# A change to a kernel

A Trainium2 kernel in raw Bass. Each change is traced through the code before it is run; then its result is given, and at the end why.

## The inputs

The reference program's inputs, by name, type and shape:

~~~text
x: float32 [4, 512, 512]
ctx_2048: float32 [4, 64, 512]
mask_BxS2_ik0: int32 [4, 64]
L0_xattn_Wq: float32 [512, 512]
L0_xattn_bq: float32 [512]
L0_xattn_Wk: float32 [512, 512]
L0_xattn_bk: float32 [512]
L0_xattn_Wv: float32 [512, 512]
L0_xattn_bv: float32 [512]
L0_xattn_Wo: float32 [512, 512]
L0_xattn_bo: float32 [512]
L0_xattn_ln_gamma: float32 [512]
L0_xattn_ln_beta: float32 [512]
L0_xattn_residual_scale: float32 []
L0_ffn_router_w: float32 [8, 512]
L0_ffn_down_w: float32 [8, 16, 512]
L0_ffn_up_w: float32 [8, 512, 16]
~~~

## The kernel

This version passes the check below. Parts that the changes do not touch are left out, as marked.

~~~python
from contextlib import ExitStack
import numpy as np
import concourse.bass as bass
from concourse import mybir
ALU = mybir.AluOpType
ACT = mybir.ActivationFunctionType
AX = mybir.AxisListType
F32 = mybir.dt.float32
F32R = mybir.dt.float32r
I32 = mybir.dt.int32
U8 = mybir.dt.uint8
P = 128
NH = 16
E = 8
EPS = 1e-5
RES_SCALE_MAX = 0.3
CLIP = 50.0
LIM = 10000.0
WARM = 22
WARM_MORE = 5
FLT_MAX = float(np.finfo(np.float32).max)
FLT_MIN = float(np.finfo(np.float32).tiny)
RING_R = (
# ... lines 24 to 27 left out
RING_T = (
    "h00 h01 h02 h03 h10 h11 h12 h13 h20 h21 h22 h23 n00 n01 n02 n03 h30 h31 h32 h33 n10 n11 n12 a00 n13 "
    "a01 n20 n21 n22 a10 a11 n23 a20 n30 n31 n32 n33 a21 a30 a31")
RING_V = (
    "m0 s00 s01 v00 v01 v02 v03 s10 v10 v11 s11 v12 v13 s20 f00 f01 f02 s21 v20 v21 v22 v23 f03 f10 f11 "
    "f12 s30 f13 s31 v30 v31 v32 v33 f20 f21 f22 f23 f30 f31 f32 f33")
class Ring:
    def __init__(self, banks, uses, apart={}):
        self.banks = banks
        self.apart = apart
        self.all = uses.split()
    def kind(self, use):
        return self.apart.get(use[0], "")
    def bank(self, use):
        return self.all.index(use) % self.banks
    def count(self, use, every=False):
        kinds = ("", "Q") if every else (self.kind(use),)
        return sum(self.kind(u) in kinds for u in self.all[:self.all.index(use) + 1])
    def freed(self, use):
        at = self.all.index(use) - self.banks
        return None if at < 0 else (self.kind(self.all[at]), self.count(self.all[at]))
def build(nc, x, ctx_t, mask_t, wq_t, bq, wk_t, bk, wv_t, bv, wo_t, bo, gamma, beta, rs, router_t, down_t, up_t, out):
    B, S, H = x.shape
    T = ctx_t.shape[1] // B
    HD = H // NH
    EI = up_t.shape[0]
    EXP_I = EI // E
    KC = H // P
    NT = S // P
    NP = NH // 2
    FW = EI + E
    SCALE = 1.0 / float(np.sqrt(HD))
    EXP_HI = float(np.exp(np.float64(CLIP)))
    EXP_LO = float(np.exp(np.float64(-CLIP)))
    ONE = 1.0 + 1e-8
    assert T * 2 == P and H % P == 0 and S == NT * P and HD == 32 and NT == 4 and EI == P
    ring_r = Ring(4, RING_R, apart={"S": "S", "U": "U", "Q": "Q", "K": "Q"})
# ... lines 65 to 67 left out
    with stack:
        def sb(name, shape, dt=F32):
            return stack.enter_context(nc.sbuf_tensor(name, shape, dt))
        def sem(name):
            return stack.enter_context(nc.semaphore(name))
        def split(name, shape):
            return sb(name + "_hi", shape, F32R), sb(name + "_lo", shape, F32R)
# ... lines 75 to 101 left out
        x1t_hi, x1t_lo = split("x1t", [P, NT, KC, P])
        hidden = sb("hidden", [P, NT * (EI + FW + EI)])
        hid_tanh = hidden[:, 0:NT * EI].rearrange("p (t n) -> p t n", t=NT)
        hid_lg = hidden[:, NT * EI:NT * (EI + FW)].rearrange("p (t n) -> p t n", t=NT)
        hid, lg = hid_lg[:, :, 0:EI], hid_lg[:, :, EI:FW]
        hid_out = hidden[:, NT * (EI + FW):]
        hidg = hid_out.rearrange("p (t n) -> p t n", t=NT)
        bv_bc, up_raw = hidden[:, 0:H], hidden[:, H:2 * H]
        ctx_lim = hidden[:, 0:KC * B * T].rearrange("p (k n) -> p k n", k=KC)
        hidt_hi, hidt_lo = split("hidt", [EI, NT, P])
        ident = sb("ident", [P, P])
        least = sb("least", [P, E, E])
        ones_k = sb("ones_k", [P, P], F32R)
        ones_f = sb("ones_f", [P, P])
        bo_raw = hid_out[0:33, :]
        bo_hl = sb("bo_hl", [P, H], F32R)
        bo_hi32 = hidt_hi[0:33, :, :].rearrange("p t n -> p (t n)")
        gamma_bc = sb("gamma_bc", [P, H])
        gamma_rs = gamma_bc
        beta_bc = sb("beta_bc", [P, H])
        bq_sb = sb("bq_sb", [P, KC])
        bk_sb = sb("bk_sb", [P, KC])
        rs_raw = sb("rs_raw", [P, 1])
        act_first = sb("act_first", [P, 1])
        rs_sb = sb("rs_sb", [P, 1])
        rs_sq = sb("rs_sq", [P, 1])
        mask_sb = sb("mask_sb", [P, B], I32)
        attend = sb("attend", [P, B])
        exp_max = sb("exp_max", [P, B])
# ... lines 131 to 140 left out
        n_sq = sb("n_sq", [P, NT])
        w_st = sb("w_st", [P, KC + 1, 6])
        w_mv = sb("w_mv", [P, KC + 1, 2])
        n_ve = sb("n_ve", [P, NT])
        n_rstd = sb("n_rstd", [P, NT])
# ... lines 146 to 156 left out
        def banks(name, n):
            return [stack.enter_context(nc.psum_tensor(f"{name}{i}", [P, 512], F32)) for i in range(n)]
        ps_r4 = stack.enter_context(nc.psum_tensor("ps_r", [P, 4 * 512], F32))
        ps_r = [ps_r4[:, 512 * k:512 * (k + 1)] for k in range(4)]
        ps_t, ps_v = banks("ps_t", 2), banks("ps_v", 2)
        x0_in, x0b_in, x1_in, x2_in, x3_in, ctx_in, wq_in, wk_in, wv_in, wo_in, ffn_in = [
            sem(n) for n in ("x0_in", "x0b_in", "x1_in", "x2_in", "x3_in", "ctx_in", "wq_in", "wk_in", "wv_in", "wo_in",
                             "ffn_in")]
        bqk_in, mask_in, rs_bo_in, bv_in, gamma_in, beta_in = [
            sem(n) for n in ("bqk_in", "mask_in", "rs_bo_in", "bv_in", "gamma_in", "beta_in")]
        stored = sem("stored")
        mm_full, mm_free, t_full, t_free = sem("mm_full"), sem("mm_free"), sem("t_full"), sem("t_free")
        s_full, v_full, v_free = sem("s_full"), sem("v_full"), sem("v_free")
        exp_ok = sem("exp_ok")
        u_full, u_free = sem("u_full"), sem("u_free")
        q_ok = sem("q_ok")
        mm_freed = {"": mm_free, "S": exp_ok, "U": u_free, "Q": q_ok}
        zeroed, ident_ok, half_ok, least_ok, ones_ok = (
            sem("zeroed"), sem("ident_ok"), sem("half_ok"), sem("least_ok"), sem("ones_ok"))
        bo_step, rs_step, mask_step = (
            sem("bo_step"), sem("rs_step"), sem("mask_step"))
        ctx_part, ctx_ok = sem("ctx_part"), sem("ctx_ok")
        wq_hi_ok, wq_lo_ok, wo_hi_ok, wo_lo_ok, ffn_hi_ok, ffn_lo_ok = [
            sem(n) for n in ("wq_hi_ok", "wq_lo_ok", "wo_hi_ok", "wo_lo_ok", "ffn_hi_ok", "ffn_lo_ok")]
        v_ok = sem("v_ok")
        ln_st_ok, ln_mv_ok, ln_ve_ok, ln_rstd_ok, hs_ok = (
            sem("ln_st_ok"), sem("ln_mv_ok"), sem("ln_ve_ok"), sem("ln_rstd_ok"), sem("hs_ok"))
        hst_hi_ok = sem("hst_hi_ok")
        probs_ok = sem("probs_ok")
        rz_out, spread_ok, sum_ones_ok = sem("rz_out"), sem("spread_ok"), sem("sum_ones_ok")
        attt_hi_ok, attt_lo_ok = sem("attt_hi_ok"), sem("attt_lo_ok")
        xb_ok = sem("xb_ok")
        average_ok = sem("average_ok")
        d_sq_ok, d_ve_ok, d_rstd_ok, x1_ok = sem("d_sq_ok"), sem("d_ve_ok"), sem("d_rstd_ok"), sem("x1_ok")
        n_sq_ok, n_ve_ok, n_rstd_ok, x1t_hi_ok = sem("n_sq_ok"), sem("n_ve_ok"), sem("n_rstd_ok"), sem("x1t_hi_ok")
        w_st_ok, w_mv_ok, wo_mid_ok, bo_mid_ok = sem("w_st_ok"), sem("w_mv_ok"), sem("wo_mid_ok"), sem("bo_mid_ok")
        tanh_ok, cross_ok, lmax_ok, lsub_ok, lexp_ok = (
            sem("tanh_ok"), sem("cross_ok"), sem("lmax_ok"), sem("lsub_ok"), sem("lexp_ok"))
        diff_ok, beats_ok, rank_ok, kept_ok, lsum_ok, lrec_ok, gate_ok, hid_ok, hidg_ok, hidt_hi_ok = [
            sem(n) for n in ("diff_ok", "beats_ok", "rank_ok", "kept_ok", "lsum_ok", "lrec_ok", "gate_ok",
                             "hid_ok", "hidg_ok", "hidt_hi_ok")]
        scratch = nc.dram_tensor("rz_scratch", [2, P, P], F32, kind="Internal").ap()
        block = stack.enter_context(nc.Block())
        def wide(w):
            return w.rearrange("(k p) n -> p k n", p=P)
        x_tiles = x.rearrange("b (t p) h -> p (b t) h", p=P)
        out_tiles = out.rearrange("b (t p) h -> p (b t) h", p=P)
        def rows(v, n):
            return v.rearrange("(a h) -> a h", a=1).broadcast_to([n, H])
        @block.sync
        def _(sp):
            sp.dma_start(xs[:, 0:2, :], x_tiles[:, 0:2, :]).then_inc(x0_in, 16)
            sp.dma_start(xs[:, 2:NT, :], x_tiles[:, 2:NT, :]).then_inc(x0b_in, 16)
            sp.dma_start(ctx_sb[:, :, :], wide(ctx_t)).then_inc(ctx_in, 16)
            sp.dma_start(wk[:, :, :], wide(wk_t)).then_inc(wk_in, 16)
            sp.dma_start(wq_raw[:, :, :], wide(wq_t)).then_inc(wq_in, 16)
            sp.dma_start(bk_sb[:, :], bk).then_inc(bqk_in, 16)
            sp.dma_start(bq_sb[:, :], bq).then_inc(bqk_in, 16)
            for half in range(2):
                sp.dma_start(mask_sb[half * T:(half + 1) * T, :], mask_t).then_inc(mask_in, 16)
            sp.dma_start(rs_raw[:, :], rs.broadcast_to([P, 1])).then_inc(rs_bo_in, 16)
            sp.dma_start(bo_raw[:, :], rows(bo, 33)).then_inc(rs_bo_in, 16)
            sp.dma_start(wv_raw[:, :, :], wide(wv_t)).then_inc(wv_in, 16)
            sp.dma_start(xs[:, NT:2 * NT, :], x_tiles[:, NT:2 * NT, :]).then_inc(x1_in, 16)
            sp.wait_ge(ctx_ok, 2)
            sp.dma_start(dr_raw[:, :, 0:EI], wide(down_t)).then_inc(ffn_in, 16)
            sp.dma_start(dr_raw[:, :, EI:FW], wide(router_t)).then_inc(ffn_in, 16)
            sp.dma_start(up_raw[:, :], up_t).then_inc(ffn_in, 16)
            sp.dma_start(bv_bc[:, :], rows(bv, P)).then_inc(bv_in, 16)
            sp.dma_start(gamma_bc[:, :], rows(gamma, P)).then_inc(gamma_in, 16)
            sp.dma_start(beta_bc[:, :], rows(beta, P)).then_inc(beta_in, 16)
            sp.dma_start(wo_raw[:, :, :], wide(wo_t)).then_inc(wo_in, 16)
            def load(b):
                if b == 2:
                    sp.wait_ge(mm_full, ring_r.count("V1", every=True))
                else:
                    sp.wait_ge(wo_lo_ok, KC)
                sp.dma_start(xs[:, b * NT:(b + 1) * NT, :], x_tiles[:, b * NT:(b + 1) * NT, :]
                             ).then_inc((x2_in, x3_in)[b - 2], 16)
            def spread(b, g):
                sp.wait_ge(v_free, ring_v.count(f"s{b}{g}"))
                if b:
                    sp.wait_ge(spread_ok, 64 * (2 * b + g - 1))
                sp.dma_start(scratch[g, :, :], rz[:, g, :]).then_inc(rz_out, 16)
                if b:
                    sp.wait_ge(attt_lo_ok, KC * (b - 1) + 2 * g + 2)
                sp.wait_ge(rz_out, 16 * (2 * b + g + 1))
                for i in range(4):
                    of_head = scratch[g, HD * i:HD * i + 2 * NT, :].rearrange("(a r) m -> a (r m)", a=1)
                    sp.dma_start(att[HD * i:HD * (i + 1), 2 * g:2 * g + 2, :].rearrange("p j n -> p (j n)"),
                                 of_head.broadcast_to([HD, 2 * S])).then_inc(spread_ok, 16)
            def store(b, t):
                sp.wait_ge(u_free, ring_r.count(f"U{b}{t}"))
                sp.dma_start(out_tiles[:, bass.ds(NT * b + t, 1), :],
                             xs[:, bass.ds(NT * b + t, 1), :]).then_inc(stored, 16)
# ... lines 252 to 268 left out
            store(1, 3)
            store(2, 0)
            store(2, 1)
            store(2, 2)
            store(2, 3)
            store(3, 0)
            store(3, 1)
            store(3, 2)
            store(3, 3)
            sp.wait_ge(stored, 16 * B * NT)
        @block.tensor
        def _(pe):
            def passes(dst, pairs, start=True, stop=True):
                n = len(pairs)
                for i, (w, m) in enumerate(pairs):
                    last = pe.matmul(dst, w, m, start=start and i == 0, stop=stop and i == n - 1)
                return last
            def three(hi_w, lo_w, hi_m, lo_m):
                return [(hi_w, hi_m), (hi_w, lo_m), (lo_w, hi_m)]
            def take(use):
                freed = ring_r.freed(use)
                if freed:
                    pe.wait_ge(mm_freed[freed[0]], freed[1])
                return ring_r.bank(use)
            def take_one(ring, use, free):
                freed = ring.freed(use)
                if freed:
                    pe.wait_ge(free, freed[1])
                return ring.bank(use)
            def transposes(use, src):
                bank = ps_t[take_one(ring_t, use, t_free)]
                for c in range(len(src)):
                    mmi = pe.transpose(bank[:, c * P:(c + 1) * P], src[c], ident[:, :])
                mmi.then_inc(t_full, 1)
            def chunks(buffer, t):
                return [buffer[:, t, c * P:(c + 1) * P] for c in range(KC)]
            def hs_transpose(b, t):
                pe.wait_ge(hs_ok, NT * b + t + 1)
                transposes(f"h{b}{t}", chunks(hs, t))
            def query(b, m):
                k = take(f"Q{b}{m}")
                if m == 0:
                    pe.wait_ge(t_free, ring_t.count(f"h{b}3"))
                pairs = []
                for c in range(KC):
                    cols = slice(m * P, (m + 1) * P)
                    pairs += three(wq_hi[:, c, cols], wq_lo[:, c, cols], hst_hi[:, :, c, :], hst_lo[:, :, c, :])
                passes(ps_r[k][:, :], pairs).then_inc(mm_full, 1)
            def keys(half):
                for m in range(KC):
                    bank = ps_r[ring_r.bank(f"K{m}")]
                    chunks_in = (2 * half, 2 * half + 1)
                    mmi = passes(bank[:, 0:B * T],
                                 [(wk[:, c, m * P:(m + 1) * P], ctx_clean[:, c, :]) for c in chunks_in],
                                 start=half == 0, stop=half == 1)
                    if half == 1:
                        mmi.then_inc(mm_full, 1)
            def values(j):
                k = take(f"V{j}")
                pe.wait_ge(wv_in, 16)
                passes(ps_r[k][:, :], [(ctx_clean[:, c, j * P:(j + 1) * P], wv_raw[:, c, :]) for c in range(KC)]
                       ).then_inc(mm_full, 1)
            def scores(b, r):
                pe.wait_ge(q_ok, ring_r.count(f"Q{b}{2 * r + 1}"))
                out = [ps_r[take(f"S{b}{4 * r + i}")] for i in range(4)]
                for j in range(2):
                    c = 2 * r + j
                    for i in range(4):
                        rows_in = slice(HD * i, HD * (i + 1))
                        mmi = pe.matmul(out[i][j * T:(j + 1) * T, :], k_sb[rows_in, c, b * T:(b + 1) * T],
                                        q_sb[rows_in, c, :], start=True, stop=True)
                        if j == 1 and i % 2 == 1:
                            mmi.then_inc(s_full, 1)
            def sums(b, g):
                k = take_one(ring_v, f"s{b}{g}", v_free)
                if b == 0:
                    pe.wait_ge(sum_ones_ok, 2 * NT)
                pe.wait_ge(probs_ok, KC * b + 2 * g + 2)
                for n in range(NT):
                    for i in range(4):
                        mmi = pe.matmul(ps_v[k][HD * i:HD * (i + 1), 0:P],
                                        sum_ones[:, n, :, :].rearrange("p a m -> p (a m)"),
                                        probs[:, 4 * g + i, n * P:(n + 1) * P], start=n == 0, stop=n == NT - 1)
                mmi.then_inc(v_full, 1)
            def weigh(b, g):
                bank = [ps_v[take_one(ring_v, f"v{b}{2 * g + j}", v_free)] for j in range(2)]
                if b == 0:
                    pe.wait_ge(mm_free, ring_r.count("V1"))
                for i in range(4):
                    for j in range(2):
                        rows_in = slice(T * j, T * (j + 1))
                        mmi = pe.matmul(bank[j][HD * i:HD * (i + 1), :], v_sb[rows_in, b, g, HD * i:HD * (i + 1)],
                                        probs[rows_in, 4 * g + i, :], start=True, stop=True)
                        if i == 3:
                            mmi.then_inc(v_full, 1)
            def project(b, t):
                if (b, t) == (0, 0):
                    pe.wait_ge(wo_hi_ok, KC)
                    pe.wait_ge(wo_lo_ok, KC)
                    pe.wait_ge(bo_step, 3)
                    pe.wait_ge(ones_ok, 1)
                pe.wait_ge(attt_lo_ok, KC * (b + 1))
                k = take(f"W{b}{t}")
                pairs = [(ones_k[:, :], bo_hl[:, :])]
                for c in range(KC):
                    pairs += three(attt_hi[:, t, c, :], attt_lo[:, t, c, :], wo_hi[:, c, :], wo_lo[:, c, :])
                passes(ps_r[k][:, :], pairs).then_inc(mm_full, 1)
            def x1_transpose(b, t):
                pe.wait_ge(x1_ok, NT * b + t + 1)
                transposes(f"n{b}{t}", chunks(xs, NT * b + t))
            def expert_means():
                k = take_one(ring_v, "m0", v_free)
                pe.wait_ge(average_ok, 1)
                pe.wait_ge(ffn_in, 48)
                passes(ps_v[k][:, 0:FW], [(average[:, :], dr_raw[:, c, :]) for c in range(KC)]).then_inc(v_full, 1)
            def down(b, t):
                if (b, t) == (0, 0):
                    pe.wait_ge(ffn_hi_ok, 2)
                    pe.wait_ge(ffn_lo_ok, 2)
# ... lines 388 to 390 left out
                for c in range(KC):
                    last = c == KC - 1
                    if last:
                        pe.matmul(cross, x1t_lo[:, t, c, :], dr_hi[:, c, :], start=False, stop=False)
                    mmi = pe.matmul(both, x1t_hi[:, t, c, :], dr_hl[:, c, :, :].rearrange("p a n -> p (a n)"),
                                    start=c == 0, stop=last)
                    if not last:
                        pe.matmul(cross, x1t_lo[:, t, c, :], dr_hi[:, c, :], start=False, stop=False)
                mmi.then_inc(v_full, 1)
            def hid_transpose(b, j):
                pe.wait_ge(hidg_ok, 2 * b + j + 1)
                transposes(f"a{b}{j}", [hidg[:, 2 * j + i, :] for i in range(2)])
            def up(b, t):
                if t % 2 == 0:
                    pe.wait_ge(t_free, ring_t.count(f"a{b}{t // 2}"))
                k = take(f"U{b}{t}")
                passes(ps_r[k][:, :], three(hidt_hi[:, t, :], hidt_lo[:, t, :], up_hi[:, :], up_lo[:, :])
                       ).then_inc(u_full, 1)
            pe.wait_ge(average_ok, 1)
            for _ in range(WARM):
                pe.matmul(ps_r[3][:, 0:P], average[:, :], average[:, :], start=True, stop=True)
            pe.wait_ge(ident_ok, 1)
            hs_transpose(0, 0)
            hs_transpose(0, 1)
# ... lines 415 to 553 left out
        def _(act):
            def hi(use, dst, done):
                act.wait_ge(t_full, ring_t.count(use))
                c = dst.shape[1]
                act.copy(dst, ps_t[ring_t.bank(use)][:, 0:c * P].rearrange("p (c n) -> p c n", c=c)
                         ).then_inc(done, 1)
            def hs_norm(b, t):
                if b == 0:
                    act.wait_ge(ln_rstd_ok, 3 * (t // 2) + 3)
                else:
                    act.wait_ge(ln_rstd_ok, 6 + 3 * b)
                    act.wait_ge(t_full, ring_t.count(f"h{b - 1}{t}"))
                if b == 3:
                    act.wait_ge(n_sq_ok, t + 1)
                tile = NT * b + t
                act.activation(hs[:, t, :], xs[:, bass.ds(tile, 1), :], ACT.Identity,
                               bias=ln_bias[:, bass.ds(tile, 1)], scale=ln_rstd[:, bass.ds(tile, 1)]
                               ).then_inc(hs_ok, 1)
            def query_out(b, m):
                act.wait_ge(mm_full, ring_r.count(f"Q{b}{m}", every=True))
                act.activation(q_sb[:, m, :], ps_r[ring_r.bank(f"Q{b}{m}")][:, :], ACT.Identity,
                               bias=bq_sb[:, m:m + 1]).then_inc(q_ok, 1)
            def key_out(m):
                act.wait_ge(mm_full, ring_r.count(f"K{m}", every=True))
                act.activation(k_sb[:, m, :], ps_r[ring_r.bank(f"K{m}")][:, 0:B * T], ACT.Identity,
                               bias=bk_sb[:, m:m + 1]).then_inc(q_ok, 1)
            def exp_scores(b, c):
                k = ring_r.bank(f"S{b}{2 * c}")
                act.wait_ge(s_full, KC * b + c + 1)
                act.activation(probs[:, 2 * c:2 * c + 2, :],
                               ps_r4[:, 512 * k:512 * (k + 2)].rearrange("p (c n) -> p c n", c=2), ACT.Exp, scale=SCALE
                               ).then_inc(exp_ok, 2)
            def hs_hi(b, t):
                hi(f"h{b}{t}", hst_hi[:, t, :, :], hst_hi_ok)
            def att_hi(b, c):
                act.wait_ge(v_free, ring_v.count(f"v{b}{c}"))
                act.copy(attt_hi[:, :, c, :], att[:, c, :].rearrange("p (t n) -> p t n", t=NT)).then_inc(attt_hi_ok, 1)
            def x1_hi(b, t):
                hi(f"n{b}{t}", x1t_hi[:, t, :, :], x1t_hi_ok)
            def hid_hi(b, j):
                hi(f"a{b}{j}", hidt_hi[:, 2 * j:2 * j + 2, :], hidt_hi_ok)
            def hidden_tanh(b, j):
                act.wait_ge(v_free, ring_v.count(f"f{b}{2 * j + 1}"))
                act.activation(hid_tanh[:, 2 * j:2 * j + 2, :], hid[:, 2 * j:2 * j + 2, :], ACT.Tanh, scale=0.5
                               ).then_inc(tanh_ok, 1)
            def exp_logits(b, j):
                act.wait_ge(lsub_ok, 2 * b + j + 1)
                act.activation(lexp[:, 2 * j:2 * j + 2, :], lsub[:, 2 * j:2 * j + 2, :], ACT.Exp).then_inc(lexp_ok, 1)
            def cross(b, t):
                act.wait_ge(v_full, ring_v.count(f"f{b}{t}"))
                act.wait_ge(n_rstd_ok, NT * b + t + 1)
                act.activation(hid_lg[:, t, :], ps_v[ring_v.bank(f"f{b}{t}")][:, FW:2 * FW], ACT.Identity,
                               scale=n_rstd[:, t:t + 1]).then_inc(cross_ok, 1)
            def projected_squares(b, t):
                n = NT * b + t + 1
                act.wait_ge(mm_full, ring_r.count(f"W{b}{t}", every=True))
                if b:
                    act.wait_ge(d_ve_ok, n - NT)
                    act.wait_ge(n_sq_ok, n - NT)
                act.activation(cen[:, t, :], ps_r[ring_r.bank(f"W{b}{t}")][:, :], ACT.Square,
                               accum_out=d_sq[:, t:t + 1]).then_inc(d_sq_ok, 1)
            def x1_squares(b, t):
                n = NT * b + t + 1
                act.wait_ge(x1_ok, n)
                if b:
                    act.wait_ge(n_ve_ok, n - NT)
                act.activation(cen[:, t, :], xs[:, bass.ds(NT * b + t, 1), :], ACT.Square, bias=n_sum[:, t:t + 1],
                               scale=-float(H), accum_out=n_sq[:, t:t + 1]).then_inc(n_sq_ok, 1)
            def up_high():
                act.wait_ge(ffn_in, 48)
                act.copy(up_hi[:, :], up_raw[:, :]).then_inc(ffn_hi_ok, 1)
            def experts_high():
                act.wait_ge(v_free, ring_v.count("m0"))
                act.copy(dr_hi[:, :, :], dr_raw[:, :, :]).then_inc(ffn_hi_ok, 1)
            def wo_high(c):
                act.wait_ge(wo_mid_ok, c + 1)
                act.copy(wo_hi[:, c, :], wo_raw[:, c, :]).then_inc(wo_hi_ok, 1)
            act.wait_ge(rs_step, 1)
            act.activation(act_first[:, :], act_first[:, :], ACT.Exp)
            for t in range(NT):
# ... lines 634 to 637 left out
            for c in range(KC):
                act.copy(wq_hi[:, c, :], wq_raw[:, c, :]).then_inc(wq_hi_ok, 1)
            hs_hi(0, 2)
            hs_hi(0, 3)
# ... lines 642 to 651 left out
            hs_norm(1, 2)
            hs_norm(1, 3)
            experts_high()
            query_out(0, 2)
            query_out(0, 3)
            hs_hi(1, 0)
            hs_hi(1, 1)
            exp_scores(0, 0)
            exp_scores(0, 1)
            hs_hi(1, 2)
            hs_hi(1, 3)
            exp_scores(0, 2)
            exp_scores(0, 3)
            query_out(1, 0)
            wo_high(0)
            wo_high(1)
            wo_high(2)
            wo_high(3)
            query_out(1, 1)
            att_hi(0, 0)
            exp_scores(1, 0)
            exp_scores(1, 1)
            hs_norm(2, 0)
            hs_norm(2, 1)
            hs_norm(2, 2)
            att_hi(0, 1)
            att_hi(0, 2)
            att_hi(0, 3)
            query_out(1, 2)
            query_out(1, 3)
            hs_hi(2, 0)
            exp_scores(1, 2)
            exp_scores(1, 3)
            projected_squares(0, 0)
            hs_hi(2, 1)
            hs_hi(2, 2)
            projected_squares(0, 1)
            hs_norm(2, 3)
            x1_squares(0, 0)
            x1_hi(0, 0)
            hs_hi(2, 3)
            hs_norm(3, 0)
            projected_squares(0, 2)
            projected_squares(0, 3)
            query_out(2, 0)
            query_out(2, 1)
            att_hi(1, 0)
            att_hi(1, 1)
            exp_scores(2, 0)
            exp_scores(2, 1)
            x1_hi(0, 1)
            x1_hi(0, 2)
            x1_hi(0, 3)
            query_out(2, 2)
            query_out(2, 3)
            att_hi(1, 2)
            hs_hi(3, 0)
            cross(0, 0)
            att_hi(1, 3)
            exp_scores(2, 2)
            exp_scores(2, 3)
            x1_squares(0, 1)
            hs_norm(3, 1)
            x1_squares(0, 2)
            hs_hi(3, 1)
            hs_norm(3, 2)
            cross(0, 1)
            hidden_tanh(0, 0)
            exp_logits(0, 0)
            cross(0, 2)
            x1_squares(0, 3)
            hs_hi(3, 2)
            hs_norm(3, 3)
            projected_squares(1, 0)
# ... lines 726 to 745 left out
            x1_squares(1, 3)
            x1_hi(1, 3)
            hid_hi(0, 0)
            att_hi(2, 2)
            att_hi(2, 3)
            query_out(3, 2)
            hid_hi(0, 1)
            query_out(3, 3)
            cross(1, 1)
            cross(1, 2)
            hidden_tanh(1, 0)
            exp_scores(3, 2)
            exp_logits(1, 0)
            exp_scores(3, 3)
            projected_squares(2, 0)
            cross(1, 3)
            hidden_tanh(1, 1)
            exp_logits(1, 1)
            x1_squares(2, 0)
            projected_squares(2, 1)
            x1_hi(2, 0)
            projected_squares(2, 2)
            projected_squares(2, 3)
            x1_squares(2, 1)
            x1_squares(2, 2)
            x1_hi(2, 1)
            x1_hi(2, 2)
            att_hi(3, 0)
            hid_hi(1, 0)
            att_hi(3, 1)
            cross(2, 0)
            att_hi(3, 2)
            att_hi(3, 3)
            x1_squares(2, 3)
            hid_hi(1, 1)
            cross(2, 1)
            cross(2, 2)
            x1_hi(2, 3)
            hidden_tanh(2, 0)
            exp_logits(2, 0)
            cross(2, 3)
            projected_squares(3, 0)
            projected_squares(3, 1)
            hidden_tanh(2, 1)
            exp_logits(2, 1)
            x1_squares(3, 0)
            x1_hi(3, 0)
            hid_hi(2, 0)
            projected_squares(3, 2)
            projected_squares(3, 3)
            cross(3, 0)
            x1_hi(3, 1)
# ... lines 798 to 813 left out
        def _(dve):
            def hold(semaphore, value):
                dve.wait_ge(semaphore, value)
                dve.nop(nofuse=True)
            def ln_stats(tiles):
                for t in tiles:
                    dve.bn_stats(ln_st[:, t, :], xs[:, t, :]).then_inc(ln_st_ok, 1)
                for t in tiles:
                    dve.wait_ge(ln_st_ok, t + 1)
                    dve.bn_aggr(ln_mv[:, t, :], ln_st[:, t, :]).then_inc(ln_mv_ok, 1)
            def lo(use, dst, hi_part, hi_ok, n):
                dve.wait_ge(hi_ok, n)
                c = dst.shape[1]
                src = ps_t[ring_t.bank(use)][:, 0:c * P].rearrange("p (c n) -> p c n", c=c)
                dve.tensor_tensor(dst, src, hi_part.bitcast(F32), ALU.subtract).then_inc(t_free, 1)
            def hs_lo(b, t):
                lo(f"h{b}{t}", hst_lo[:, t, :, :], hst_hi[:, t, :, :], hst_hi_ok, NT * b + t + 1)
            def x1_lo(b, t):
                lo(f"n{b}{t}", x1t_lo[:, t, :, :], x1t_hi[:, t, :, :], x1t_hi_ok, NT * b + t + 1)
            def hid_lo(b, j):
                ts = slice(2 * j, 2 * j + 2)
                lo(f"a{b}{j}", hidt_lo[:, ts, :], hidt_hi[:, ts, :], hidt_hi_ok, 2 * b + j + 1)
            def value_blocks(j):
                bank = ps_r[ring_r.bank(f"V{j}")]
                dve.wait_ge(mm_full, ring_r.count(f"V{j}", every=True))
                dve.wait_ge(bv_in, 16)
                for i in range(2):
# ... lines 841 to 849 left out
            def centre_experts():
                dve.wait_ge(v_full, ring_v.count("m0"))
                dve.tensor_tensor(dr_raw[:, :, :], dr_raw[:, :, :],
                                  ps_v[ring_v.bank("m0")][:, 0:FW].unsqueeze(1).broadcast_to([P, KC, FW]),
                                  ALU.subtract).then_inc(v_free, 1)
            def clip(b, c):
                ps = slice(2 * c, 2 * c + 2)
                dve.wait_ge(exp_ok, NP * b + 2 * c + 2)
                dve.tensor_scalar(probs[:, ps, :], probs[:, ps, :], EXP_LO, exp_max[:, b:b + 1], ALU.max, ALU.min
                                  ).then_inc(probs_ok, 1)
            def reciprocals(b, g):
                dve.wait_ge(v_full, ring_v.count(f"s{b}{g}"))
                dve.reciprocal(rz[:, g, :], ps_v[ring_v.bank(f"s{b}{g}")][:, 0:P]).then_inc(v_free, 1)
            def product(b, c):
                dve.wait_ge(spread_ok, 64 * (2 * b + c // 2 + 1))
                dve.wait_ge(v_full, ring_v.count(f"v{b}{c}"))
                dve.tensor_tensor(att[:, c, :], ps_v[ring_v.bank(f"v{b}{c}")][:, :], att[:, c, :], ALU.mult
                                  ).then_inc(v_free, 1)
            def scaled(b, t):
                n, bank = NT * b + t + 1, ps_r[ring_r.bank(f"W{b}{t}")]
                if (b, t) == (0, 0):
                    dve.wait_ge(rs_step, 4)
                dve.wait_ge(d_sq_ok, n)
                dve.tensor_tensor(cen[:, t, :], bank[:, :], gamma_rs[:, :], ALU.mult).then_inc(mm_free, 1)
            def residual(b, t):
                n, x_tile = NT * b + t + 1, xs[:, NT * b + t, :]
                dve.wait_ge(xb_ok, n)
                dve.wait_ge(mm_free, ring_r.count(f"W{b}{t}"))
                dve.wait_ge(d_rstd_ok, n)
                dve.scalar_tensor_tensor(x_tile, cen[:, t, :], d_rstd[:, t:t + 1], x_tile, ALU.mult, ALU.add,
                                         accum_out=n_sum[:, t:t + 1]).then_inc(x1_ok, 1)
            def add_cross(b, t):
                dve.wait_ge(cross_ok, NT * b + t + 1)
                dve.scalar_tensor_tensor(hid_lg[:, t, :], ps_v[ring_v.bank(f"f{b}{t}")][:, 0:FW], n_rstd[:, t:t + 1],
                                         hid_lg[:, t, :], ALU.mult, ALU.add).then_inc(v_free, 1)
            def largest(b, j):
                n, ts = 2 * b + j + 1, slice(2 * j, 2 * j + 2)
                dve.wait_ge(v_free, ring_v.count(f"f{b}{2 * j + 1}"))
                dve.tensor_reduce(lmax[:, ts], lg[:, ts, :], AX.X, ALU.max).then_inc(lmax_ok, 1)
                dve.wait_ge(lmax_ok, n)
                dve.tensor_tensor(lsub[:, ts, :], lg[:, ts, :], lmax[:, ts].unsqueeze(2).broadcast_to([P, 2, E]),
                                  ALU.subtract).then_inc(lsub_ok, 1)
            def gating(b, j):
                n, ts = 2 * b + j + 1, slice(2 * j, 2 * j + 2)
# ... lines 894 to 920 left out
            def finish(b, t):
                dve.wait_ge(u_full, ring_r.count(f"U{b}{t}"))
                xt = xs[:, NT * b + t, :]
                dve.tensor_tensor(xt, ps_r[ring_r.bank(f"U{b}{t}")][:, :], xt, ALU.add).then_inc(u_free, 1)
            def batch_stats(b):
                dve.wait_ge((x1_in, x2_in, x3_in)[b - 1], 16)
                ln_stats(range(b * NT, (b + 1) * NT))
            def centre_wo(c):
                if c == 0:
                    dve.wait_ge(wo_in, 16)
                dve.bn_stats(w_st[:, c, :], wo_raw[:, c, :]).then_inc(w_st_ok, 1)
                hold(w_st_ok, c + 1)
                dve.bn_aggr(w_mv[:, c, :], w_st[:, c, :]).then_inc(w_mv_ok, 1)
                dve.wait_ge(w_mv_ok, c + 1)
                dve.tensor_scalar(wo_raw[:, c, :], wo_raw[:, c, :], w_mv[:, c, 0:1], None, ALU.subtract
                                  ).then_inc(wo_mid_ok, 1)
            def scale_gamma():
                dve.wait_ge(gamma_in, 16)
                dve.tensor_scalar(gamma_rs[:, :], gamma_bc[:, :], rs_sb[:, :], None, ALU.mult).then_inc(rs_step, 1)
            dve.memset(act_first[:, :], 0.0).then_inc(rs_step, 1)
            def wq_low(c):
                dve.wait_ge(wq_hi_ok, c + 1)
                dve.tensor_tensor(wq_lo[:, c, :], wq_raw[:, c, :], wq_hi[:, c, :].bitcast(F32), ALU.subtract
                                  ).then_inc(wq_lo_ok, 1)
            def clean(half):
                clean_marks(half)
                clean_take(half)
            def clean_marks(half):
                cs = slice(2 * half, 2 * half + 2)
                dve.tensor_scalar(ctx_finite[:, cs, :], ctx_sb[:, cs, :], 0.0, 0.0, ALU.mult, ALU.is_equal
                                  ).then_inc(ctx_part, 1)
                dve.tensor_scalar(ctx_lim[:, cs, :], ctx_sb[:, cs, :], -LIM, LIM, ALU.max, ALU.min
                                  ).then_inc(ctx_part, 1)
                dve.tensor_tensor(ctx_notnan[:, cs, :], ctx_sb[:, cs, :], ctx_sb[:, cs, :], ALU.is_equal
                                  ).then_inc(ctx_part, 1)
            def clean_take(half):
                cs, n = slice(2 * half, 2 * half + 2), 4 * half
                dve.wait_ge(ctx_part, n + 3)
                dve.copy_predicated(ctx_clean[:, cs, :], ctx_notnan[:, cs, :], ctx_lim[:, cs, :]).then_inc(ctx_part, 1)
                dve.wait_ge(ctx_part, n + 4)
                dve.copy_predicated(ctx_clean[:, cs, :], ctx_finite[:, cs, :], ctx_sb[:, cs, :]).then_inc(ctx_ok, 1)
# ... lines 962 to 965 left out
            dve.wait_ge(ctx_in, 16)
            dve.wait_ge(zeroed, 1)
            clean(0)
            clean_marks(1)
# ... lines 970 to 974 left out
            hs_lo(0, 2)
            hs_lo(0, 3)
            dve.wait_ge(bqk_in, 32)
            dve.wait_ge(mask_in, 32)
            dve.tensor_scalar(attend[:, :], mask_sb[:, :], 0.5, None, ALU.is_gt).then_inc(mask_step, 1)
            dve.wait_ge(mask_step, 1)
            dve.tensor_scalar(exp_max[:, :], attend[:, :], EXP_HI - EXP_LO, EXP_LO, ALU.mult, ALU.add
                              ).then_inc(mask_step, 1)
            dve.wait_ge(rs_bo_in, 32)
            dve.tensor_scalar(rs_sb[:, :], rs_raw[:, :], 0.0, RES_SCALE_MAX, ALU.max, ALU.min).then_inc(rs_step, 1)
            dve.wait_ge(rs_step, 2)
            dve.tensor_scalar(rs_sq[:, :], rs_sb[:, :], rs_sb[:, :], 1.0 / H, ALU.mult, ALU.mult).then_inc(rs_step, 1)
            dve.bn_stats(w_st[0:33, KC, :], bo_raw[:, :]).then_inc(bo_mid_ok, 1)
            dve.wait_ge(bo_mid_ok, 1)
            dve.bn_aggr(w_mv[0:33, KC, :], w_st[0:33, KC, :]).then_inc(bo_mid_ok, 1)
            dve.wait_ge(bo_mid_ok, 2)
            dve.tensor_scalar(bo_raw[:, :], bo_raw[:, :], w_mv[0:33, KC, 0:1], None, ALU.subtract
                              ).then_inc(bo_mid_ok, 1)
            dve.wait_ge(bo_mid_ok, 3)
            dve.wait_ge(zeroed, 5)
            dve.tensor_copy(bo_hl[0:1, :], bo_raw[0:1, :]).then_inc(bo_step, 1)
            dve.tensor_copy(bo_hi32[32:33, :], bo_raw[32:33, :]).then_inc(bo_step, 1)
            dve.tensor_copy(ones_k[:, :], ones_f[:, :]).then_inc(ones_ok, 1)
            dve.wait_ge(bo_step, 2)
            dve.tensor_tensor(bo_hl[32:33, :], bo_raw[32:33, :], bo_hi32[32:33, :].bitcast(F32), ALU.subtract
                              ).then_inc(bo_step, 1)
            dve.wait_ge(mask_step, 2)
            batch_stats(1)
            centre_wo(0)
            centre_wo(1)
            centre_experts()
            centre_wo(2)
            value_blocks(0)
            value_blocks(1)
            centre_wo(3)
            scale_gamma()
            hs_lo(1, 0)
            hs_lo(1, 1)
# ... lines 1013 to 1169 left out
        def _(pool):
            def ln_power(i, first, last):
                some = slice(first, last)
                pool.wait_ge(ln_mv_ok, last)
                pool.tensor_scalar(ln_ve[:, some], ln_mv[:, some, 1], 1.0, EPS, ALU.mult, ALU.add).then_inc(ln_ve_ok, 1)
                pool.wait_ge(ln_ve_ok, i + 1)
                pool.tensor_tensor(ln_rstd[:, some], ln_ve[:, some], minus_half[:, some], ALU.pow
                                   ).then_inc(ln_rstd_ok, 1)
                pool.wait_ge(ln_rstd_ok, 3 * i + 1)
                pool.tensor_tensor(ln_bias[:, some], ln_mv[:, some, 0], ln_rstd[:, some], ALU.mult
                                   ).then_inc(ln_rstd_ok, 1)
                pool.wait_ge(ln_rstd_ok, 3 * i + 2)
                pool.tensor_scalar(ln_bias[:, some], ln_bias[:, some], -1.0, 0.0, ALU.mult, ALU.add
                                   ).then_inc(ln_rstd_ok, 1)
            def add_beta(b, t):
                if (b, t) == (0, 0):
                    pool.wait_ge(beta_in, 16)
                pool.wait_ge(hs_ok, NT * b + t + 1)
                xt = xs[:, NT * b + t, :]
                pool.tensor_tensor(xt, xt, beta_bc[:, :], ALU.add).then_inc(xb_ok, 1)
            def att_lo(b, c):
                pool.wait_ge(attt_hi_ok, KC * b + c + 1)
                pool.tensor_tensor(attt_lo[:, :, c, :], att[:, c, :].rearrange("p (t n) -> p t n", t=NT),
                                   attt_hi[:, :, c, :].bitcast(F32), ALU.subtract).then_inc(attt_lo_ok, 1)
            def residual_powers(b, t):
                n = NT * b + t + 1
                if (b, t) == (0, 0):
                    pool.wait_ge(rs_step, 3)
                pool.wait_ge(d_sq_ok, n)
                pool.tensor_scalar(d_ve[:, t:t + 1], d_sq[:, t:t + 1], rs_sq[:, :], EPS, ALU.mult, ALU.add
                                   ).then_inc(d_ve_ok, 1)
                pool.wait_ge(d_ve_ok, n)
                pool.tensor_tensor(d_rstd[:, t:t + 1], d_ve[:, t:t + 1], minus_half[:, 0:1], ALU.pow
                                   ).then_inc(d_rstd_ok, 1)
            def x1_powers(b, t):
                n = NT * b + t + 1
                pool.wait_ge(n_sq_ok, n)
                pool.tensor_scalar(n_ve[:, t:t + 1], n_sq[:, t:t + 1], 1.0 / float(H) ** 3, EPS, ALU.mult, ALU.add
                                   ).then_inc(n_ve_ok, 1)
                pool.wait_ge(n_ve_ok, n)
                pool.tensor_tensor(n_rstd[:, t:t + 1], n_ve[:, t:t + 1], minus_half[:, 0:1], ALU.pow
                                   ).then_inc(n_rstd_ok, 1)
            def rivals(b, j):
                ts = slice(2 * j, 2 * j + 2)
                mine = lg[:, ts, :].unsqueeze(3).broadcast_to([P, 2, E, E])
                other = lg[:, ts, :].unsqueeze(2).broadcast_to([P, 2, E, E])
                pool.wait_ge(v_free, ring_v.count(f"f{b}{2 * j + 1}"))
                pool.tensor_tensor(diff[:, ts, :, :], other, mine, ALU.subtract).then_inc(diff_ok, 1)
            def batch_power(b):
                ln_power(b + 1, b * NT, (b + 1) * NT)
            def wo_low(c):
                pool.wait_ge(wo_hi_ok, c + 1)
                pool.tensor_tensor(wo_lo[:, c, :], wo_raw[:, c, :], wo_hi[:, c, :].bitcast(F32), ALU.subtract
                                   ).then_inc(wo_lo_ok, 1)
            def up_low():
                pool.wait_ge(ffn_hi_ok, 1)
                pool.tensor_tensor(up_lo[:, :], up_raw[:, :], up_hi[:, :].bitcast(F32), ALU.subtract
                                   ).then_inc(ffn_lo_ok, 1)
            def experts_low():
                pool.wait_ge(ffn_hi_ok, 2)
                pool.tensor_tensor(dr_lo[:, :, :], dr_raw[:, :, :], dr_hi[:, :, :].bitcast(F32), ALU.subtract
                                   ).then_inc(ffn_lo_ok, 1)
            pool.memset(average[:, :], 1.0 / H).then_inc(average_ok, 1)
            pool.memset(ctx_clean[:, :, :], 0.0).then_inc(zeroed, 1)
            pool.memset(ident[:, :], 0.0).then_inc(zeroed, 1)
            pool.memset(least[:, :, :], -FLT_MIN).then_inc(zeroed, 1)
            pool.wait_ge(zeroed, 3)
            pool.affine_select(out=ident[:, :], in_=ident[:, :], compare_op=ALU.not_equal, fill=1.0, base=0,
                               pattern=[[-1, P]], channel_multiplier=1).then_inc(ident_ok, 1)
            pool.affine_select(out=least[:, :, :], in_=least[:, :, :], compare_op=ALU.is_gt, fill=0.0, base=0,
                               pattern=[[1, E], [-1, E]], channel_multiplier=0).then_inc(least_ok, 1)
            pool.memset(minus_half[:, :], -0.5).then_inc(half_ok, 1)
            pool.memset(ones_f[:, :], 1.0).then_inc(zeroed, 1)
            pool.memset(bo_hl[:, :].bitcast(F32), 0.0).then_inc(zeroed, 1)
            pool.memset(sum_ones[:, :, :, :], 0.0).then_inc(zeroed, 1)
            pool.wait_ge(half_ok, 1)
            ln_power(0, 0, 2)
            ln_power(1, 2, NT)
            pool.wait_ge(zeroed, 6)
            pool.wait_ge(ln_rstd_ok, 6)
            for j in range(2):
                if j:
                    pool.wait_ge(sum_ones_ok, NT * j)
                for n in range(NT):
                    pool.memset(sum_ones[j * T:(j + 1) * T, n, :, NT * j + n], ONE).then_inc(sum_ones_ok, 1)
            pool.wait_ge(sum_ones_ok, 2 * NT)
            pool.wait_ge(least_ok, 1)
            batch_power(1)
            up_low()
            add_beta(0, 0)
            experts_low()
# ... lines 1261 to 1337 left out
def _transposed(a):
    return np.ascontiguousarray(np.swapaxes(a, -1, -2))
def kernel(x, ctx_2048, mask_BxS2_ik0, L0_xattn_Wq, L0_xattn_bq, L0_xattn_Wk, L0_xattn_bk, L0_xattn_Wv, L0_xattn_bv,
# ... lines 1341 to 1345 left out
    H = x.shape[-1]
# ... lines 1347 to 1366 left out
    args = [nc.dram_tensor(n, v.shape, mybir.dt.from_np(v.dtype), kind="ExternalInput").ap() for n, v in arrays.items()]
    args.append(nc.dram_tensor("out", x.shape, mybir.dt.float32, kind="ExternalOutput").ap())
# ... lines 1369 to 1372 left out
~~~

## The check

Each version is built for the chip and then run in the instruction-level simulator with its race detector on. The run must end, and the outputs must be finite and agree with the reference within bounds. A version can fail by a data race, a semaphore race, a deadlock, NaN or inf, wrong values, a read of memory that it has not written, or a refusal by the build. The simulator fills memory that was never written with NaN and refuses most reads of bytes that still belong to an earlier tile.

## Change 1, to the kernel above

~~~diff
--- before.py
+++ after.py
@@ -111,11 +111,7 @@
         hidt_hi, hidt_lo = split("hidt", [EI, NT, P])
         ident = sb("ident", [P, P])
         least = sb("least", [P, E, E])
-        ones_k = sb("ones_k", [P, P], F32R)
-        ones_f = sb("ones_f", [P, P])
-        bo_raw = hid_out[0:33, :]
-        bo_hl = sb("bo_hl", [P, H], F32R)
-        bo_hi32 = hidt_hi[0:33, :, :].rearrange("p t n -> p (t n)")
+        bo_bc = sb("bo_bc", [P, H])
         gamma_bc = sb("gamma_bc", [P, H])
         gamma_rs = gamma_bc
         beta_bc = sb("beta_bc", [P, H])
@@ -171,10 +167,9 @@
         u_full, u_free = sem("u_full"), sem("u_free")
         q_ok = sem("q_ok")
         mm_freed = {"": mm_free, "S": exp_ok, "U": u_free, "Q": q_ok}
-        zeroed, ident_ok, half_ok, least_ok, ones_ok = (
-            sem("zeroed"), sem("ident_ok"), sem("half_ok"), sem("least_ok"), sem("ones_ok"))
-        bo_step, rs_step, mask_step = (
-            sem("bo_step"), sem("rs_step"), sem("mask_step"))
+        zeroed, ident_ok, half_ok, least_ok = sem("zeroed"), sem("ident_ok"), sem("half_ok"), sem("least_ok")
+        rs_step, mask_step = sem("rs_step"), sem("mask_step")
+        seeded = sem("seeded")
         ctx_part, ctx_ok = sem("ctx_part"), sem("ctx_ok")
         wq_hi_ok, wq_lo_ok, wo_hi_ok, wo_lo_ok, ffn_hi_ok, ffn_lo_ok = [
             sem(n) for n in ("wq_hi_ok", "wq_lo_ok", "wo_hi_ok", "wo_lo_ok", "ffn_hi_ok", "ffn_lo_ok")]
@@ -215,7 +210,7 @@
             for half in range(2):
                 sp.dma_start(mask_sb[half * T:(half + 1) * T, :], mask_t).then_inc(mask_in, 16)
             sp.dma_start(rs_raw[:, :], rs.broadcast_to([P, 1])).then_inc(rs_bo_in, 16)
-            sp.dma_start(bo_raw[:, :], rows(bo, 33)).then_inc(rs_bo_in, 16)
+            sp.dma_start(bo_bc[:, :], rows(bo, P)).then_inc(rs_bo_in, 16)
             sp.dma_start(wv_raw[:, :, :], wide(wv_t)).then_inc(wv_in, 16)
             sp.dma_start(xs[:, NT:2 * NT, :], x_tiles[:, NT:2 * NT, :]).then_inc(x1_in, 16)
             sp.wait_ge(ctx_ok, 2)
@@ -278,10 +273,11 @@
             sp.wait_ge(stored, 16 * B * NT)
         @block.tensor
         def _(pe):
-            def passes(dst, pairs, start=True, stop=True):
+            def passes(dst, pairs, start=True, stop=True, unseen=False):
                 n = len(pairs)
                 for i, (w, m) in enumerate(pairs):
-                    last = pe.matmul(dst, w, m, start=start and i == 0, stop=stop and i == n - 1)
+                    last = pe.matmul(dst, w, m, start=start and i == 0, stop=stop and i == n - 1,
+                                     skip_group_check=unseen)
                 return last
             def three(hi_w, lo_w, hi_m, lo_m):
                 return [(hi_w, hi_m), (hi_w, lo_m), (lo_w, hi_m)]
@@ -365,14 +361,13 @@
                 if (b, t) == (0, 0):
                     pe.wait_ge(wo_hi_ok, KC)
                     pe.wait_ge(wo_lo_ok, KC)
-                    pe.wait_ge(bo_step, 3)
-                    pe.wait_ge(ones_ok, 1)
                 pe.wait_ge(attt_lo_ok, KC * (b + 1))
-                k = take(f"W{b}{t}")
-                pairs = [(ones_k[:, :], bo_hl[:, :])]
+                pe.wait_ge(seeded, NT * b + t + 1)
+                k = ring_r.bank(f"W{b}{t}")
+                pairs = []
                 for c in range(KC):
                     pairs += three(attt_hi[:, t, c, :], attt_lo[:, t, c, :], wo_hi[:, c, :], wo_lo[:, c, :])
-                passes(ps_r[k][:, :], pairs).then_inc(mm_full, 1)
+                passes(ps_r[k][:, :], pairs, start=False, unseen=True).then_inc(mm_full, 1)
             def x1_transpose(b, t):
                 pe.wait_ge(x1_ok, NT * b + t + 1)
                 transposes(f"n{b}{t}", chunks(xs, NT * b + t))
@@ -604,6 +599,12 @@
                 act.wait_ge(n_rstd_ok, NT * b + t + 1)
                 act.activation(hid_lg[:, t, :], ps_v[ring_v.bank(f"f{b}{t}")][:, FW:2 * FW], ACT.Identity,
                                scale=n_rstd[:, t:t + 1]).then_inc(cross_ok, 1)
+            def seed(b, t):
+                freed = ring_r.freed(f"W{b}{t}")
+                if (b, t) == (0, 0):
+                    act.wait_ge(bo_mid_ok, 3)
+                act.wait_ge(mm_freed[freed[0]], freed[1])
+                act.copy(ps_r[ring_r.bank(f"W{b}{t}")][:, :], bo_bc[:, :]).then_inc(seeded, 1)
             def projected_squares(b, t):
                 n = NT * b + t + 1
                 act.wait_ge(mm_full, ring_r.count(f"W{b}{t}", every=True))
@@ -661,7 +662,11 @@
             hs_hi(1, 2)
             hs_hi(1, 3)
             exp_scores(0, 2)
+            seed(0, 0)
+            seed(0, 1)
             exp_scores(0, 3)
+            seed(0, 2)
+            seed(0, 3)
             query_out(1, 0)
             wo_high(0)
             wo_high(1)
@@ -681,7 +686,11 @@
             query_out(1, 3)
             hs_hi(2, 0)
             exp_scores(1, 2)
+            seed(1, 0)
+            seed(1, 1)
             exp_scores(1, 3)
+            seed(1, 2)
+            seed(1, 3)
             projected_squares(0, 0)
             hs_hi(2, 1)
             hs_hi(2, 2)
@@ -709,7 +718,11 @@
             cross(0, 0)
             att_hi(1, 3)
             exp_scores(2, 2)
+            seed(2, 0)
+            seed(2, 1)
             exp_scores(2, 3)
+            seed(2, 2)
+            seed(2, 3)
             x1_squares(0, 1)
             hs_norm(3, 1)
             x1_squares(0, 2)
@@ -778,10 +791,14 @@
             att_hi(3, 3)
             x1_squares(2, 3)
             hid_hi(1, 1)
+            seed(3, 0)
+            seed(3, 1)
             cross(2, 1)
             cross(2, 2)
             x1_hi(2, 3)
             hidden_tanh(2, 0)
+            seed(3, 2)
+            seed(3, 3)
             exp_logits(2, 0)
             cross(2, 3)
             projected_squares(3, 0)
@@ -984,20 +1001,12 @@
             dve.tensor_scalar(rs_sb[:, :], rs_raw[:, :], 0.0, RES_SCALE_MAX, ALU.max, ALU.min).then_inc(rs_step, 1)
             dve.wait_ge(rs_step, 2)
             dve.tensor_scalar(rs_sq[:, :], rs_sb[:, :], rs_sb[:, :], 1.0 / H, ALU.mult, ALU.mult).then_inc(rs_step, 1)
-            dve.bn_stats(w_st[0:33, KC, :], bo_raw[:, :]).then_inc(bo_mid_ok, 1)
+            dve.bn_stats(w_st[:, KC, :], bo_bc[:, :]).then_inc(bo_mid_ok, 1)
             dve.wait_ge(bo_mid_ok, 1)
-            dve.bn_aggr(w_mv[0:33, KC, :], w_st[0:33, KC, :]).then_inc(bo_mid_ok, 1)
+            dve.bn_aggr(w_mv[:, KC, :], w_st[:, KC, :]).then_inc(bo_mid_ok, 1)
             dve.wait_ge(bo_mid_ok, 2)
-            dve.tensor_scalar(bo_raw[:, :], bo_raw[:, :], w_mv[0:33, KC, 0:1], None, ALU.subtract
+            dve.tensor_scalar(bo_bc[:, :], bo_bc[:, :], w_mv[:, KC, 0:1], None, ALU.subtract
                               ).then_inc(bo_mid_ok, 1)
-            dve.wait_ge(bo_mid_ok, 3)
-            dve.wait_ge(zeroed, 5)
-            dve.tensor_copy(bo_hl[0:1, :], bo_raw[0:1, :]).then_inc(bo_step, 1)
-            dve.tensor_copy(bo_hi32[32:33, :], bo_raw[32:33, :]).then_inc(bo_step, 1)
-            dve.tensor_copy(ones_k[:, :], ones_f[:, :]).then_inc(ones_ok, 1)
-            dve.wait_ge(bo_step, 2)
-            dve.tensor_tensor(bo_hl[32:33, :], bo_raw[32:33, :], bo_hi32[32:33, :].bitcast(F32), ALU.subtract
-                              ).then_inc(bo_step, 1)
             dve.wait_ge(mask_step, 2)
             batch_stats(1)
             centre_wo(0)
@@ -1239,13 +1248,11 @@
             pool.affine_select(out=least[:, :, :], in_=least[:, :, :], compare_op=ALU.is_gt, fill=0.0, base=0,
                                pattern=[[1, E], [-1, E]], channel_multiplier=0).then_inc(least_ok, 1)
             pool.memset(minus_half[:, :], -0.5).then_inc(half_ok, 1)
-            pool.memset(ones_f[:, :], 1.0).then_inc(zeroed, 1)
-            pool.memset(bo_hl[:, :].bitcast(F32), 0.0).then_inc(zeroed, 1)
             pool.memset(sum_ones[:, :, :, :], 0.0).then_inc(zeroed, 1)
             pool.wait_ge(half_ok, 1)
             ln_power(0, 0, 2)
             ln_power(1, 2, NT)
-            pool.wait_ge(zeroed, 6)
+            pool.wait_ge(zeroed, 4)
             pool.wait_ge(ln_rstd_ok, 6)
             for j in range(2):
                 if j:
~~~

### Trace

1. The diff, in order.
   - Buffers: `ones_k`, `ones_f`, `bo_raw`, `bo_hl` and `bo_hi32` go; `bo_bc` [128, 512] F32 comes.
   - Semaphores: `ones_ok` and `bo_step` go; `seeded` comes.
   - Sync: the `bo` load fills `bo_bc` on 128 partitions.
   - Tensor: `passes` gains `unseen`; `project` drops two waits, its `take` and the ones pair, waits on `seeded`, and runs with `start=False`.
   - Scalar: new `seed(b, t)` writes a `ps_r` bank; 16 calls are placed in the queue.
   - Vector: `bo` is centred on 128 partitions; the copies and the split go.
   - GpSimd: two memsets go; `zeroed` is awaited at 4.

2. Space and names. The removed tiles free 512 + 512 + 2048 bytes per partition and `bo_bc` adds 2048, so usage falls. `bo_raw` and `bo_hi32` were views. No printed line still uses a removed name.

3. Does `bo_bc` hold data before it is read? The load increments `rs_bo_in`, and Vector passes `dve.wait_ge(rs_bo_in, 32)`, which needs both loads in full. `bn_stats`, `bn_aggr` and the subtract are chained through `bo_mid_ok` 1 and 2; the subtract makes it 3. `seed(0, 0)` waits for 3, and the later seeds follow it on the same queue. Vector does not read `bo_bc` again. Statistics land in column `KC` = 4 of `w_st` and `w_mv`, apart from columns 0 to 3 of `centre_wo`. This closes.

4. Does `zeroed` still count correctly? The remaining increments are `ctx_clean`, `ident`, `least` and `sum_ones`: 4. The wait at 3 comes after the first three, and the wait at 4 covers `sum_ones` before its columns are set. Vector's removed `wait_ge(zeroed, 5)` guarded `bo_hl` and `ones_f`, both gone; its `wait_ge(zeroed, 1)` for `ctx_clean` remains. This closes.

5. Would the matmuls add to the seed? The Trainium skill's PSUM page says ScalarE writes do not alter the written bits, and a matmul without the first flag adds where a bit is set. A preceding score bank gets `start=True` matmuls on partitions 0–63 and then 64–127, each over 512 columns; they clear and set different quadrants, so every bit ends set. `U` and `Q` also write all 128 partitions by 512 columns. A nonzero seed therefore survives when the previous user is one of these. The same page warns that this holds only where the bits are set, and here they are. The write is 4-byte F32 by ScalarE into PSUM, which is legal.

6. Is `seeded` well ordered? Only Scalar increments it, in the order 00, 01, 02, 03, 10, and so on to 33. `project(b, t)` waits for `4b + t + 1`. The bank's release is now awaited by Scalar through `act.wait_ge(mm_freed[freed[0]], freed[1])`, so PE gets it through `seeded`. What remains is whether that release can arrive at the place in Scalar's queue where each seed stands.

7. Which use does `W00` displace? `freed` names the use four places earlier in `RING_R`. That string is left out, but the order of the passing code's Scalar queue constrains it. Let `W00` have index p. The use at p + 4 takes its bank only after `mm_free` counts `W00`. That increment comes from `scaled(0, 0)`, which waits `d_sq_ok` 1, which comes from `projected_squares(0, 0)`.
   In Scalar's queue the lines before `projected_squares(0, 0)` include `query_out(1, 0)` through `query_out(1, 3)` and `exp_scores(1, 0)` through `exp_scores(1, 3)`. If any of Q10–Q13 or S10–S17 sat at p + 4 or later, its matmul would wait for `projected_squares(0, 0)` while Scalar stood at its reader, ahead of that line. The passing version would then hang. So all twelve lie at p + 3 or earlier.

8. Could `W00` still precede some of S14–S17? `scores` takes four banks in one call, and `project` takes its bank outside that call. With `W00` before the whole group, S17 would be at p + 4 or later, which step 7 excludes. `W00` therefore follows S17. The displaced use at p − 4 is S14 if `W00` is next after S17, and a later use if anything stands between. For S14 the pair is `("S", 13)`: eight scores of batch 0 plus S10–S14.

9. Run Scalar's queue to `seed(0, 0)`. It stands right after `exp_scores(0, 2)`. Each `exp_scores` adds 2 to `exp_ok`, so `exp_scores(0, 0)`, `(0, 1)` and `(0, 2)` make 6. `seed(0, 0)` then waits `exp_ok >= 13`. The increments 7 to 14 come from `exp_scores(0, 3)`, `(1, 0)`, `(1, 1)` and `(1, 2)`, all further down the same queue. No other printed engine line increments `exp_ok`. The Trainium skill's PSUM page says ScalarE's queue is strict FIFO, so nothing behind the waiting copy can overtake it. The value stays at 6.

10. Can another displaced use rescue it? A use later than S14 but before `W00` is either a later score, needing an even higher `exp_ok`, or something following S17 in PE order. PE cannot issue S14–S17 before Q13's output, as `scores(1, 1)` waits `q_ok` for Q13, and `query_out(1, 3)` also stands behind the seed. So such a use is equally unreachable.

11. The other seeds, briefly. `seed(1, 0)` follows `exp_scores(1, 2)`, yet `projected_squares(1, 0)` comes only after `exp_scores(2, 3)`, so the same reasoning puts `W10` after S24–S27. `seed(2, 0)` follows `exp_scores(2, 2)`, while `projected_squares(2, 0)` follows `exp_scores(3, 3)`. Each stands one batch early. For batch 3 there is no later score group; its seeds are placed late, and whether their release arrives rests on unprinted ring and Vector lines.

12. Weighing. The seeding arithmetic, its written bits, `bo_bc` and the `zeroed` count all close. The first three batches' seeds wait for releases that Scalar itself would produce later. `seed(0, 0)` stops Scalar on every schedule: PE then lacks the batch-0 releases and query outputs, Vector and GpSimd starve, and `stored` never reaches its total. The inference about `RING_R` rests on the passing version ending. The forecast is a hang at the first seed, before any wrong value can be stored.

Verdict before the run: it deadlocks (chance of passing: 4 in 100).

### Result

The version deadlocked.

~~~text
DeadlockException: Deadlock detected!
simulate(): machine quiescent with 64 timeline(s) still parked — deadlock:
  core 0 I-1549: parked on SemWait { wait: SyncWait { sync_type: semaphore, id: 125, ant_name: Some("exp_ok"), wait_mode: sem_ge_imm, wait_value: Some(13), wait_reg: None }, receive_overhead_ns: 8 }
  core 0 I-2079: parked on SemWait { wait: SyncWait { sync_type: semaphore, id: 125, ant_name: Some("exp_ok"), wait_mode: sem_ge_imm, wait_value: Some(8), wait_reg: None }, receive_overhead_ns: 7 }
  core 0 I-2666: parked on SemWait { wait: SyncWait { sync_type: semaphore, id: 146, ant_name: Some("ln_mv_ok"), wait_mode: sem_ge_imm, wait_value: Some(12), wait_reg: None }, receive_overhead_ns: 35 }
[cut]
~~~

## Trying a fix

Steps 9 and 11 found this: I-1549's `exp_ok` wait for 13 is `seed(0, 0)`, ahead of its own releases. Batches 0 to 2 move behind `exp_scores(1, 3)`, `(2, 3)` and `(3, 3)`; `seed(3, t)` stays, as no printed line convicts it.

~~~diff
--- before.py
+++ after.py
@@ -663,9 +663,5 @@
             hs_hi(1, 3)
             exp_scores(0, 2)
-            seed(0, 0)
-            seed(0, 1)
             exp_scores(0, 3)
-            seed(0, 2)
-            seed(0, 3)
             query_out(1, 0)
             wo_high(0)
@@ -687,9 +683,9 @@
             hs_hi(2, 0)
             exp_scores(1, 2)
-            seed(1, 0)
-            seed(1, 1)
             exp_scores(1, 3)
-            seed(1, 2)
-            seed(1, 3)
+            seed(0, 0)
+            seed(0, 1)
+            seed(0, 2)
+            seed(0, 3)
             projected_squares(0, 0)
             hs_hi(2, 1)
@@ -719,9 +715,9 @@
             att_hi(1, 3)
             exp_scores(2, 2)
-            seed(2, 0)
-            seed(2, 1)
             exp_scores(2, 3)
-            seed(2, 2)
-            seed(2, 3)
+            seed(1, 0)
+            seed(1, 1)
+            seed(1, 2)
+            seed(1, 3)
             x1_squares(0, 1)
             hs_norm(3, 1)
@@ -771,4 +767,8 @@
             exp_logits(1, 0)
             exp_scores(3, 3)
+            seed(2, 0)
+            seed(2, 1)
+            seed(2, 2)
+            seed(2, 3)
             projected_squares(2, 0)
             cross(1, 3)
~~~

After `exp_scores(1, 3)`, `exp_ok` reaches 16, which covers the wait for 13 and the likely 14 to 16. Batches 1 and 2 likely follow the same pattern. The order of `seeded` is kept, and no count or space total changes. The risk is a left-out ring use between the projections of a batch, or a batch 3 release that needs a Scalar line behind its seed. A pass is likelier than not. Chance of passing: 73 in 100.

The patched version passed the check.

The patch cures the self-wait in the simulator; it was not run on a chip. It gives up some early seeding: the first two seeds of batches 0 to 2 now also stand behind an `exp_scores` that batch 0's first two likely do not need. The try rested the batch 1 and 2 moves, and the waits of 14 to 16, on the left-out ring; no hunk was tested alone. No further place to mend shows.

## Why change 1 failed

The deciding rule comes from the code's semaphore counts and from the Trainium skill's PSUM page: ScalarE's queue is strict FIFO, so a wait there cannot be met by an increment that stands behind it. In the passing kernel PE awaited the bank release in `take`, which did not hold up Scalar. A chip would hang too (not run).

The trace in hindsight. Step 9 decided it. Steps 7 and 8 inferred the place of `W00` from the passing order because `RING_R` is left out; the awaited count agrees with that inference. Step 11's early seeds for batches 1 and 2 are moved in the patched version; that they alone would hang is not run. Step 11's doubt about batch 3 is settled for the simulator: those seeds stay in place and the patched version ends. Its pass also bears out, in the simulator, the seeding arithmetic of step 5.

To carry over. When a bank-release wait moves from the PE queue to another engine's in-order queue, compute the awaited count and check that this engine's own increments up to that value all stand ahead of the wait, and that no counted increment of another engine needs an instruction that stands behind it.
